# A change to a kernel

A Trainium2 kernel in Tile for eight cores. Each change is traced through the code before it is run; then its result is given, and at the end why.

## The inputs

From the reference program:

~~~python
kernel_name = 'mk_sandwich_d1_jaxref_r4_f5bb2b'
~~~

The reference program's inputs, by name, type and shape, before any split over the cores:

~~~text
L0_attn_x: bfloat16 [8, 512, 256]
L0_attn_Wqk_t: bfloat16 [256, 256]
L0_attn_Wv_t: bfloat16 [256, 256]
L0_attn_Wo_t: bfloat16 [256, 256]
L0_attn_tau_t: bfloat16 [16, 1, 1]
L0_attn_Wqk_c: bfloat16 [256, 256]
L0_attn_Wv_c: bfloat16 [256, 256]
L0_attn_Wo_c: bfloat16 [256, 256]
L0_attn_tau_c: bfloat16 [8, 1, 1]
L0_attn_ln1_w: bfloat16 [256]
L0_attn_ln1_b: bfloat16 [256]
L0_attn_ln2_w: bfloat16 [256]
L0_attn_ln2_b: bfloat16 [256]
L0_attn_gamma1: bfloat16 [256]
L0_attn_gamma2: bfloat16 [256]
L0_ffn_w_router: bfloat16 [256, 8]
L0_ffn_w1: bfloat16 [8, 256, 1024]
L0_ffn_b1: bfloat16 [8, 1024]
L0_ffn_w2: bfloat16 [8, 1024, 256]
L0_ffn_b2: bfloat16 [8, 256]
~~~

## The kernel

This version passes the check below.

~~~python
import concourse.bass as bass
from concourse import mybir
from concourse.libnrt import TRN2_NUM_CORES_PER_NODE as NODE
from concourse.libnrt import PhysicalAddress, get_dma_mask_from_physical, logical_to_physical_core_id
BF = mybir.dt.bfloat16
F = mybir.dt.float32
U32 = mybir.dt.uint32
I16 = mybir.dt.int16
I32 = mybir.dt.int32
ET = mybir.EngineType
A = mybir.AluOpType
AF = mybir.ActivationFunctionType
X = mybir.AxisListType.X
EPS = 1e-5
NSB = 8
WHY = "counts of this core's 512 tokens, bounded by construction"
def phys(logical, node):
    return logical_to_physical_core_id(logical, node, trn_type="TRN2")
def mask(src, dst, node):
    return get_dma_mask_from_physical(phys(src, node), phys(dst, node))
def input_shard_spec():
    return {"L0_attn_x": (("core_a", "core_b", "hbm"), None, None)}
def kernel(tc, ins, outs):
    nc = tc.nc
    def behind(inst, prev):
        tc.add_manual_dep(inst.ins, prev.ins.name, mybir.DependencyInfo(mybir.DependencyClass.NoSync, mybir.DependencyReason.DATA))
    with tc.tile_pool(name="cp", bufs=1) as cp, tc.tile_pool(name="sp", bufs=2) as sp:
        ap_cm = tc.tile_pool(name="ap", bufs=2)
        wp = ap_cm.__enter__()
        pp_cm = tc.tile_pool(name="pp", bufs=1, space=bass.MemoryType.PSUM)
        pp = pp_cm.__enter__()
        n_ps = [0]
        def big(dt=F):
            n_ps[0] += 1
            return pp.tile([128, 1024 if dt == F else 2048], dt, name=f"big{n_ps[0]}", tag="big", bufs=3)
        def sm(dt=F):
            n_ps[0] += 1
            return pp.tile([128, 512 if dt == F else 1024], dt, name=f"sm{n_ps[0]}", tag="sm", bufs=2)
        nc.scalar.preload_act_table_set("natural_log_exp_and_others")
        x = cp.tile([128, 4, 256], BF, name="x")
        nc.sync.dma_start(out=x[:], in_=ins["L0_attn_x"][0].rearrange("(t p) d -> p t d", p=128))
        rows = cp.tile([88, 128], BF, name="rows")
        tau_b = cp.tile([128, 16], BF, name="tau_b")
        nc.sync.dma_start(out=tau_b[:], in_=ins["L0_attn_tau_t"].rearrange("h a b -> (a b h)").partition_broadcast(128))
        for i, n in enumerate(["L0_attn_ln1_w", "L0_attn_ln1_b", "L0_attn_ln2_w", "L0_attn_ln2_b"]):
            nc.sync.dma_start(out=rows[64 + 2 * i : 66 + 2 * i, :], in_=ins[n].rearrange("(k p) -> k p", p=128))
        nc.sync.dma_start(out=rows[0:64, :], in_=ins["L0_ffn_b1"].rearrange("e (m p) -> (e m) p", p=128))
        nc.sync.dma_start(out=rows[72:88, :], in_=ins["L0_ffn_b2"].rearrange("e (k p) -> (e k) p", p=128))
        def loadw(name, dst):
            nc.sync.dma_start(out=dst, in_=ins[name].rearrange("(k p) e -> p k e", p=128))
        wt = wp.tile([128, 2, 512], BF, name="wt", bufs=1)
        loadw("L0_attn_Wqk_t", wt[:, :, 0:256])
        loadw("L0_attn_Wv_t", wt[:, :, 256:512])
        wo_t = wp.tile([128, 2, 264], BF, name="wo_t", bufs=1)
        loadw("L0_attn_Wo_t", wo_t[:, :, 0:256])
        gam = wp.tile([128, 2, 256], BF, name="gam", bufs=1)
        nc.sync.dma_start(out=gam[:, 0, :], in_=ins["L0_attn_gamma1"][:].partition_broadcast(128))
        nc.sync.dma_start(out=gam[:, 1, :], in_=ins["L0_attn_gamma2"][:].partition_broadcast(128))
        wqk_c = wp.tile([128, 2, 256], BF, name="wqk_c", bufs=1)
        loadw("L0_attn_Wqk_c", wqk_c[:])
        wv_c = wp.tile([128, 2, 256], BF, name="wv_c", bufs=1)
        loadw("L0_attn_Wv_c", wv_c[:])
        wo_c = wp.tile([128, 2, 264], BF, name="wo_c", bufs=1)
        loadw("L0_attn_Wo_c", wo_c[:, :, 0:256])
        tauc_b = cp.tile([128, 8], BF, name="tauc_b")
        nc.sync.dma_start(out=tauc_b[:], in_=ins["L0_attn_tau_c"].rearrange("h a b -> (a b h)").partition_broadcast(128))
        wr = cp.tile([128, 2, 8], BF, name="wr")
        loadw("L0_ffn_w_router", wr[:])
        w1 = cp.tile([128, 8, 2, 1024], BF, name="w1")
        w2 = cp.tile([128, 8, 8, 256], BF, name="w2")
        for e in range(8):
            nc.sync.dma_start(out=w1[:, e, :, :], in_=ins["L0_ffn_w1"][e].rearrange("(k p) h -> p k h", p=128))
            nc.sync.dma_start(out=w2[:, e, :, :], in_=ins["L0_ffn_w2"][e].rearrange("(k p) h -> p k h", p=128))
        ident = cp.tile([128, 128], BF, name="ident")
        nc.gpsimd.memset(ident[:], 1.0)
        nc.gpsimd.affine_select(out=ident[:], in_=ident[:], compare_op=A.is_equal, fill=0.0, base=0,
                                pattern=[[-1, 128]], channel_multiplier=1)
        epst = cp.tile([128, 1], F, name="epst")
        nc.gpsimd.memset(epst[:], EPS)
        qA = wp.tile([128, 4, 16, 32], BF, name="qA", bufs=1)
        qB = wp.tile([128, 4, 16, 32], BF, name="qB", bufs=1)
        nc.gpsimd.memset(qA[:, :, :, 16:32], 0.0)
        nc.gpsimd.memset(qA[:, :, :, 19:22], 1.0)
        nc.gpsimd.memset(qB[:, :, :, 16:32], 0.0)
        nc.gpsimd.memset(qB[:, :, :, 16:19], 1.0)
        V = wp.tile([128, 4, 16, 17], BF, name="V", bufs=1)
        nc.gpsimd.memset(V[:, :, :, 16:17], 1.0)
        onesF = wp.tile([128, 128], F, name="onesF", bufs=1)
        nc.gpsimd.memset(onesF[:], 1.0)
        cmask = wp.tile([128, 128], F, name="cmask", bufs=1)
        nc.gpsimd.memset(cmask[:], -1e30)
        for hh in range(4):
            nc.gpsimd.memset(cmask[32 * hh : 32 * hh + 32, 32 * hh : 32 * hh + 32], 0.0)
        iota8 = cp.tile([128, 4, 8], F, name="iota8")
        for e in range(8):
            nc.gpsimd.memset(iota8[:, :, e : e + 1], float(e))
        utri = cp.tile([128, 128], BF, name="utri")
        nc.gpsimd.memset(utri[:], 1.0)
        nc.gpsimd.affine_select(out=utri[:], in_=utri[:], compare_op=A.is_gt, fill=0.0, base=0,
                                pattern=[[1, 128]], channel_multiplier=-1)
        onesB = cp.tile([128, 128], BF, name="onesB")
        nc.gpsimd.memset(onesB[:], 1.0)
        iota1 = cp.tile([128, 512], I16, name="iota1")
        nc.gpsimd.iota(iota1[:], pattern=[[1, 512]], base=0, channel_multiplier=0)
        every = cp.tile([128, 4, 8, 256], BF, name="every")
        xg = cp.tile([128, 2, 2, 1024], BF, name="xg")
        yeb = [cp.tile([128, 2, 1024], BF, name=f"ye{i}") for i in range(2)]
        def stats(src, name):
            mv = cp.tile([128, 4, 2], F, name="mv" + name)
            for t in range(4):
                st = sp.tile([128, 6], F, name="st", tag="st", bufs=4)
                nc.vector.bn_stats(out=st[:], in_=src(t))
                nc.vector.bn_aggr(out=mv[:, t, :], in_=st[:])
            return mv
        def rstd(var, name):
            r = cp.tile([128, 4, 1], F, name="r" + name)
            nc.scalar.activation(r[:], var, AF.Ln, bias=epst[:])
            nc.scalar.activation(r[:], r[:], AF.Exp, scale=-0.5)
            return r
        mv0 = stats(lambda t: x[:, t, :], "0")
        r0 = rstd(mv0[:, :, 1:2], "0")
        var1 = cp.tile([128, 4, 1], F, name="var1")
        nc.vector.tensor_tensor(out=var1[:], in0=mv0[:, :, 1:2], in1=r0[:], op=A.mult)
        nc.vector.tensor_tensor(out=var1[:], in0=var1[:], in1=r0[:], op=A.mult)
        r1 = rstd(var1[:], "1")
        nc.vector.tensor_tensor(out=r1[:], in0=r1[:], in1=r0[:], op=A.mult)
        st16 = cp.tile([128, 16], F, name="st16")
        nc.vector.tensor_scalar(out=st16[:], in0=tau_b[:], scalar1=-0.25, scalar2=1e-30, op0=A.mult, op1=A.max)
        nc.vector.scalar_tensor_tensor(out=st16[:], in0=tau_b[:], scalar=0.25, in1=st16[:], op0=A.mult, op1=A.max)
        nc.scalar.activation(st16[:], st16[:], AF.Ln)
        nc.scalar.activation(st16[:], st16[:], AF.Exp, scale=0.5)
        for k in range(2):
            wv_ = wt[:, k, 0:256].rearrange("p (h d) -> p h d", d=16)
            nc.vector.tensor_tensor(out=wv_, in0=wv_, in1=st16[:].unsqueeze(2).to_broadcast([128, 16, 16]), op=A.mult)
        for k in range(2):
            nc.gpsimd.tensor_tensor(out=wo_t[:, k, 0:256], in0=wo_t[:, k, 0:256], in1=gam[:, 0, :], op=A.mult)
            nc.gpsimd.tensor_tensor(out=wo_c[:, k, 0:256], in0=wo_c[:, k, 0:256], in1=gam[:, 1, :], op=A.mult)
        vec = cp.tile([128, 88], F, name="vec")
        vps = sm(BF)
        nc.tensor.transpose(vps[:, 0:88], rows[:], ident[0:88, 0:88])
        nc.vector.tensor_copy(out=vec[:], in_=vps[:, 0:88])
        xh = wp.tile([128, 4, 256], BF, name="xh", bufs=1)
        for t in range(4):
            nc.vector.tensor_scalar(out=xh[:, t, :], in0=x[:, t, :], scalar1=mv0[:, t, 0:1], scalar2=r1[:, t, :],
                                    op0=A.subtract, op1=A.mult)
        def ln_transpose(src, iw, ib, name):
            lnT = wp.tile([128, 2, 512], BF, name=name, bufs=1)
            for k in range(2):
                ps = sm(BF)
                for t in range(4):
                    nc.tensor.transpose(ps[:, t * 128 : t * 128 + 128], src[:, t, k * 128 : k * 128 + 128], ident[:])
                if iw is None:
                    nc.vector.tensor_copy(out=lnT[:, k, :], in_=ps[:, 0:512])
                else:
                    nc.vector.tensor_scalar(out=lnT[:, k, :], in0=ps[:, 0:512], scalar1=vec[:, iw + k : iw + k + 1],
                                            scalar2=vec[:, ib + k : ib + k + 1], op0=A.mult, op1=A.add)
            return lnT
        lnT = ln_transpose(xh, 64, 66, "lnT")
        q2 = cp.tile([128, 4, 16], F, name="q2")
        for t in range(4):
            ps = sm()
            for k in range(2):
                nc.tensor.matmul(ps[:], lhsT=lnT[:, k, t * 128 : t * 128 + 128], rhs=wt[:, k, :], start=k == 0, stop=k == 1)
            qs = ps[:, 0:256].rearrange("p (h d) -> p h d", d=16)
            nc.scalar.copy(out=qA[:, t, :, 0:16], in_=qs)
            nc.scalar.copy(out=qB[:, t, :, 0:16], in_=qs)
            nc.vector.tensor_copy(out=V[:, t, :, 0:16], in_=ps[:, 256:512].rearrange("p (h d) -> p h d", d=16))
            sq = wp.tile([128, 16, 16], F, name="sq", tag="sq")
            nc.vector.tensor_tensor(out=sq[:], in0=qA[:, t, :, 0:16], in1=qA[:, t, :, 0:16], op=A.mult)
            nc.vector.reduce_sum(out=q2[:, t, :], in_=sq[:], axis=X)
        rem = cp.tile([128, 4, 16], F, name="rem")
        nc.vector.tensor_scalar(out=q2[:], in0=q2[:], scalar1=-0.5, scalar2=None, op0=A.mult)
        nc.vector.tensor_copy(out=qA[:, :, :, 16:17].rearrange("p t h o -> p t (h o)"), in_=q2[:])
        nc.vector.tensor_tensor(out=rem[:], in0=q2[:], in1=qA[:, :, :, 16:17].rearrange("p t h o -> p t (h o)"), op=A.subtract)
        nc.vector.tensor_copy(out=qA[:, :, :, 17:18].rearrange("p t h o -> p t (h o)"), in_=rem[:])
        nc.vector.tensor_tensor(out=rem[:], in0=rem[:], in1=qA[:, :, :, 17:18].rearrange("p t h o -> p t (h o)"), op=A.subtract)
        nc.vector.tensor_copy(out=qA[:, :, :, 18:19].rearrange("p t h o -> p t (h o)"), in_=rem[:])
        nc.vector.tensor_copy(out=qB[:, :, :, 19:22].rearrange("p t h o -> p (t h) o"),
                              in_=qA[:, :, :, 16:19].rearrange("p t h o -> p (t h) o"))
        aT = wp.tile([128, 4, 512], BF, name="aT", bufs=1)
        bT = wp.tile([128, 4, 512], BF, name="bT", bufs=1)
        for gp in range(2):
            for src, dst in ((qA, aT), (qB, bT)):
                ps = sm(BF)
                for gi in range(2):
                    for t in range(4):
                        nc.tensor.transpose(
                            ps[:, gi * 512 + t * 128 : gi * 512 + t * 128 + 128],
                            src[:, t, (2 * gp + gi) * 4 : (2 * gp + gi) * 4 + 4, :].rearrange("p h d -> p (h d)"), ident[:])
                nc.vector.tensor_copy(out=dst[:, 2 * gp : 2 * gp + 2, :].rearrange("p g n -> p (g n)"), in_=ps[:])
        y0h = wp.tile([128, 4, 256], BF, name="y0h", bufs=1)
        y0l = wp.tile([128, 4, 256], BF, name="y0l", bufs=1)
        Xc = cp.tile([128, 4, 8], F, name="Xc")
        XR = cp.tile([128, 4, 8], F, name="XR")
        csb = cp.tile([128, 8], F, name="csb")
        tauc = cp.tile([128, 2], F, name="tauc")
        def side():
            y0 = wp.tile([128, 4, 256], F, name="y0", bufs=1)
            for t in range(4):
                nc.vector.tensor_scalar(out=y0[:, t, :], in0=x[:, t, :], scalar1=mv0[:, t, 0:1], scalar2=r0[:, t, :],
                                        op0=A.subtract, op1=A.mult)
                nc.gpsimd.tensor_copy(out=y0h[:, t, :], in_=y0[:, t, :])
                nc.gpsimd.tensor_tensor(out=y0l[:, t, :], in0=y0[:, t, :], in1=y0h[:, t, :], op=A.subtract)
            nc.gpsimd.memset(xg[:, :, :, 512:1024], 0.0)
            for i in range(2):
                nc.gpsimd.memset(yeb[i][:], 0.0)
            for hh in range(4):
                nc.vector.tensor_scalar(out=tauc[32 * hh : 32 * hh + 32, :], in0=tauc_b[32 * hh : 32 * hh + 32, hh:8:4],
                                        scalar1=2.0 * 512.0 ** -0.5, scalar2=None, op0=A.mult)
            xT = ln_transpose(x, None, None, "xT")
            ps = sm()
            for t in range(4):
                for k in range(2):
                    nc.tensor.matmul(ps[:, t * 8 : t * 8 + 8], lhsT=xT[:, k, t * 128 : t * 128 + 128], rhs=wr[:, k, :],
                                     start=k == 0, stop=k == 1)
            for k in range(2):
                nc.tensor.matmul(ps[:, 32:40], lhsT=onesB[:], rhs=wr[:, k, :], start=k == 0, stop=k == 1)
            nc.vector.tensor_copy(out=csb[:], in_=ps[:, 32:40])
            for t in range(4):
                nc.vector.tensor_scalar(out=XR[:, t, :], in0=csb[:], scalar1=mv0[:, t, 0:1], scalar2=None, op0=A.mult)
            nc.vector.tensor_tensor(out=Xc[:].rearrange("p t e -> p (t e)"), in0=ps[:, 0:32],
                                    in1=XR[:].rearrange("p t e -> p (t e)"), op=A.subtract)
            nc.vector.tensor_tensor(out=XR[:], in0=Xc[:], in1=r0[:].to_broadcast([128, 4, 8]), op=A.mult)
            for w in (wo_t, wo_c):
                wT = wp.tile([128, 2, 256], BF, name="wT", tag="wT")
                ps = sm(BF)
                for k in range(2):
                    for j in range(2):
                        nc.tensor.transpose(ps[:, j * 256 + k * 128 : j * 256 + k * 128 + 128], w[:, k, j * 128 : j * 128 + 128], ident[:])
                nc.vector.tensor_copy(out=wT[:].rearrange("p j d -> p (j d)"), in_=ps[:, 0:512])
                ps = sm()
                for k in range(2):
                    for j in range(2):
                        nc.tensor.matmul(ps[:, k * 8 : k * 8 + 8], lhsT=wT[:, j, k * 128 : k * 128 + 128], rhs=wr[:, j, :],
                                         start=j == 0, stop=j == 1)
                nc.vector.tensor_copy(out=w[:, :, 256:264], in_=ps[:, 0:16].rearrange("p (k e) -> p k e", e=8))
        att = wp.tile([128, 4, 256], BF, name="att", bufs=1)
        for g in range(4):
            if g == 1:
                side()
            av = sm()
            avv = av[:, 0:272].rearrange("p (t h d) -> p t h d", t=4, h=4)
            for hp in range(2):
                Es = []
                for jb in range(4):
                    ps = big()
                    for i in range(2):
                        o = 32 * (2 * hp + i)
                        nc.tensor.matmul(ps[:, i * 512 : i * 512 + 512], lhsT=aT[o : o + 32, g, jb * 128 : jb * 128 + 128],
                                         rhs=bT[o : o + 32, g, :], start=True, stop=True)
                    E = wp.tile([128, 2, 512], BF, name="E", tag="E", bufs=10)
                    nc.scalar.activation(E[:].rearrange("p a n -> p (a n)"), ps[:], AF.Exp, scale=2.0)
                    Es.append(E)
                for i in range(2):
                    for ib in range(4):
                        for jb in range(4):
                            nc.tensor.matmul(avv[:, ib, 2 * hp + i, :], lhsT=Es[jb][:, i, ib * 128 : ib * 128 + 128],
                                             rhs=V[:, jb, 4 * g + 2 * hp + i, :], start=jb == 0, stop=jb == 3)
            rc = wp.tile([128, 4, 4, 1], F, name="rc", tag="rc")
            nc.vector.reciprocal(out=rc[:], in_=avv[:, :, :, 16:17])
            nc.vector.tensor_tensor(out=att[:, :, g * 64 : g * 64 + 64].rearrange("p t (h d) -> p t h d", h=4),
                                    in0=avv[:, :, :, 0:16], in1=rc[:].to_broadcast([128, 4, 4, 16]), op=A.mult)
        def lntiles(name):
            return (cp.tile([128, 4, 2], F, name="mv" + name), cp.tile([128, 4, 1], F, name="r" + name),
                    cp.tile([128, 4, 1], F, name="nm" + name))
        def bn(src, mv, t):
            st = sp.tile([128, 6], F, name="st", tag="st", bufs=4)
            nc.vector.bn_stats(out=st[:], in_=src)
            nc.vector.bn_aggr(out=mv[:, t, :], in_=st[:])
        def rs(h, r, var, scale=1.0):
            hs = slice(2 * h, 2 * h + 2)
            nc.scalar.activation(r[:, hs, :], var[:, hs, :], AF.Ln, bias=epst[:], scale=scale)
            nc.scalar.activation(r[:, hs, :], r[:, hs, :], AF.Exp, scale=-0.5)
        def neg(h, nmr, mean, r):
            hs = slice(2 * h, 2 * h + 2)
            nc.vector.scalar_tensor_tensor(out=nmr[:, hs, :], in0=mean[:, hs, :], scalar=-1.0, in1=r[:, hs, :], op0=A.mult, op1=A.mult)
        Yb = [big(), big()]
        def Yv(t, n=256):
            return Yb[t // 2][:, (t % 2) * 512 : (t % 2) * 512 + n]
        gb = big()
        def warm(n, cols=512):
            for _ in range(n):
                nc.tensor.matmul(gb[:, 512 : 512 + cols], lhsT=ident[:], rhs=wt[:, 0, 0:cols], start=True, stop=True, skip_group_check=True)
        attT = wp.tile([128, 2, 512], BF, name="attT", bufs=1)
        lcT = wp.tile([128, 2, 512], BF, name="lcT", bufs=1)
        qc = wp.tile([128, 4, 256], BF, name="qc", bufs=1)
        GI = wp.tile([128, 2, 128], F, name="GI", bufs=1)
        vT = wp.tile([128, 2, 512], BF, name="vT", bufs=1)
        L = wp.tile([128, 2, 128], F, name="L", bufs=1)
        nmx = cp.tile([128, 2], F, name="nmx")
        Pc = wp.tile([128, 2, 128], BF, name="Pc", bufs=1)
        den = cp.tile([128, 2], F, name="den")
        PW = wp.tile([128, 2, 264], BF, name="PW", bufs=1)
        mv2, r2, nm2 = lntiles("2")
        mv3, r3, nm3 = lntiles("3")
        _, r4, nm4 = lntiles("4")
        lgs = wp.tile([128, 4, 8], F, name="lgs", bufs=1)
        mc = wp.tile([128, 4, 8], F, name="mc", bufs=1)
        mx = cp.tile([128, 4, 8], F, name="mx")
        mi = cp.tile([128, 4, 8], U32, name="mi")
        x1 = cp.tile([128, 4, 256], F, name="x1")
        zh = cp.tile([128, 4, 256], BF, name="zh")
        ss = cp.tile([128, 4, 2, 2, 8], BF, name="ss")
        sf = cp.tile([128, 4, 2, 8], F, name="sf")
        mif = cp.tile([128, 4, 2], F, name="mif")
        nmc = cp.tile([128, 4, 1], F, name="nmc")
        v4 = cp.tile([128, 4, 1], F, name="v4")
        pr = cp.tile([128, 4, 8], F, name="pr")
        ps_ = cp.tile([128, 4, 1], F, name="ps_")
        gw = cp.tile([128, 4, 2], F, name="gw")
        cnti = cp.tile([1, 32], I32, name="cnti")
        cntf = cp.tile([1, 32], F, name="cntf")
        gg = cp.tile([128, 4, 2], F, name="gg")
        sq = ss[:].rearrange("p t a j e -> p t a (j e)")
        def tsl(t):
            return slice(t * 128, t * 128 + 128)
        for k in range(2):
            ps = sm(BF)
            for t in range(4):
                nc.tensor.transpose(ps[:, tsl(t)], att[:, t, k * 128 : k * 128 + 128], ident[:])
            nc.vector.tensor_copy(out=attT[:, k, 0:256], in_=ps[:, 0:256])
            nc.scalar.copy(out=attT[:, k, 256:512], in_=ps[:, 256:512])
            if k == 0:
                for t in range(4):
                    nc.tensor.matmul(Yv(t), lhsT=ident[:], rhs=y0h[:, t, :], start=True, stop=False, skip_group_check=True)
                    nc.tensor.matmul(Yv(t), lhsT=ident[:], rhs=y0l[:, t, :], start=False, stop=False, skip_group_check=True)
                    nc.tensor.matmul(Yv(t, 264), lhsT=attT[:, 0, tsl(t)], rhs=wo_t[:, 0, :], start=False, stop=False, skip_group_check=True)
        ALL = {ET.PE, ET.DVE, ET.Activation}
        with tc.manual_schedule(engines=ALL):
            for t in range(4):
                nc.tensor.matmul(Yv(t, 264), lhsT=attT[:, 1, tsl(t)], rhs=wo_t[:, 1, :], start=False, stop=True, skip_group_check=True)
            warm(4)
            bn(Yv(0), mv2, 0)
            bn(Yv(1), mv2, 1)
            rs(0, r2, mv2[:, :, 1:2])
            bn(Yv(2), mv2, 2)
            neg(0, nm2, mv2[:, :, 0:1], r2)
            bn(Yv(3), mv2, 3)
            tpp = [sm(BF), sm(BF)]
            def norm2(t):
                if t % 2 == 0:
                    nc.vector.tensor_scalar(out=xh[:, t, :], in0=Yv(t), scalar1=mv2[:, t, 0:1], scalar2=r2[:, t, :],
                                            op0=A.subtract, op1=A.mult)
                else:
                    nc.scalar.activation(xh[:, t, :], Yv(t), AF.Identity, scale=r2[:, t, :], bias=nm2[:, t, :])
                for k in range(2):
                    o = k * 256 + t % 2 * 128
                    nc.tensor.transpose(tpp[t // 2][:, o : o + 128], xh[:, t, k * 128 : k * 128 + 128], ident[:])
            def evac2(h):
                nc.vector.tensor_scalar(out=lcT[:, 0, h * 256 : h * 256 + 256], in0=tpp[h][:, 0:256], scalar1=vec[:, 68:69],
                                        scalar2=vec[:, 70:71], op0=A.mult, op1=A.add)
                nc.scalar.activation(lcT[:, 1, h * 256 : h * 256 + 256], tpp[h][:, 256:512], AF.Identity, scale=vec[:, 69:70],
                                     bias=vec[:, 71:72])
            def qk2(h):
                qps = sm()
                for i in range(2):
                    for k in range(2):
                        nc.tensor.matmul(qps[:, i * 256 : i * 256 + 256], lhsT=lcT[:, k, tsl(2 * h + i)], rhs=wqk_c[:, k, :],
                                         start=k == 0, stop=k == 1)
                nc.vector.tensor_copy(out=qc[:, 2 * h, :], in_=qps[:, 0:256])
                nc.scalar.copy(out=qc[:, 2 * h + 1, :], in_=qps[:, 256:512])
            norm2(0)
            norm2(1)
            rs(1, r2, mv2[:, :, 1:2])
            neg(1, nm2, mv2[:, :, 0:1], r2)
            norm2(2)
            norm2(3)
            evac2(0)
            evac2(1)
            qk2(0)
            qk2(1)
            gps = gb[:, 0:256]
            for t in range(4):
                for m in range(2):
                    nc.tensor.matmul(gps[:, tsl(m)], lhsT=qc[:, t, tsl(m)], rhs=qc[:, t, tsl(m)], start=t == 0 and m == 0, stop=t == 3,
                                     skip_group_check=True)
            nc.vector.scalar_tensor_tensor(out=GI[:], in0=gps.rearrange("p (m c) -> p m c", m=2), scalar=-0.5,
                                           in1=ident[:].unsqueeze(1).to_broadcast([128, 2, 128]), op0=A.mult, op1=A.mult)
            vps = [sm(), sm()]
            for m in range(2):
                for k in range(2):
                    nc.tensor.matmul(vps[m][:], lhsT=wv_c[:, k, tsl(m)], rhs=lcT[:, k, :], start=k == 0, stop=k == 1)
                nc.scalar.copy(out=vT[:, m, :], in_=vps[m][:])
                if m == 0:
                    nc.tensor.matmul(gps, lhsT=onesF[:], rhs=GI[:].rearrange("p m c -> p (m c)"), start=False, stop=True,
                                     skip_group_check=True)
            warm(3)
            for m in range(2):
                nc.vector.scalar_tensor_tensor(out=L[:, m, :], in0=gps[:, tsl(m)], scalar=tauc[:, m : m + 1], in1=cmask[:],
                                               op0=A.mult, op1=A.add)
                nc.vector.tensor_reduce(out=nmx[:, m : m + 1], in_=L[:, m, :], axis=X, op=A.max, negate=True)
                nc.scalar.activation(Pc[:, m, :], L[:, m, :], AF.Exp, bias=nmx[:, m : m + 1], accum_out=den[:, m : m + 1])
            for m in range(2):
                nc.vector.reciprocal(out=den[:, m : m + 1], in_=den[:, m : m + 1])
                nc.vector.tensor_scalar(out=Pc[:, m, :], in0=Pc[:, m, :], scalar1=den[:, m : m + 1], scalar2=None, op0=A.mult)
                ps = sm()
                nc.tensor.matmul(ps[:, 0:264], lhsT=Pc[:, m, :], rhs=wo_c[:, m, :], start=True, stop=True)
                if m == 0:
                    nc.scalar.copy(out=PW[:, m, :], in_=ps[:, 0:264])
                else:
                    nc.vector.tensor_copy(out=PW[:, m, 0:128], in_=ps[:, 0:128])
                    nc.scalar.copy(out=PW[:, m, 128:264], in_=ps[:, 128:264])
            for m in range(2):
                for t in range(4):
                    nc.tensor.matmul(Yv(t, 264), lhsT=vT[:, m, tsl(t)], rhs=PW[:, m, :], start=False, stop=m == 1, skip_group_check=True)
            warm(7)
            for t in range(4):
                bn(Yv(t), mv3, t)
                if t % 2 == 1:
                    rs(t // 2, r3, mv3[:, :, 1:2])
            nc.vector.tensor_tensor(out=mc[:], in0=mv3[:, :, 0:1].to_broadcast([128, 4, 8]),
                                    in1=csb[:].unsqueeze(1).to_broadcast([128, 4, 8]), op=A.mult)
            nc.vector.tensor_tensor(out=mc[:], in0=XR[:], in1=mc[:], op=A.subtract)
            for h in range(2):
                hs = slice(2 * h, 2 * h + 2)
                ext = Yb[h][:].rearrange("p (t n) -> p t n", t=2)[:, :, 256:264]
                nc.vector.tensor_tensor(out=mc[:, hs, :], in0=ext, in1=mc[:, hs, :], op=A.add)
            nc.vector.tensor_tensor(out=mc[:], in0=mc[:], in1=r3[:].to_broadcast([128, 4, 8]), op=A.mult)
            nc.vector.tensor_tensor(out=lgs[:], in0=mc[:], in1=Xc[:], op=A.add)
            for t in range(4):
                nc.vector.max(out=mx[:, t, :], in_=lgs[:, t, :])
            for t in range(4):
                nc.vector.max_index(out=mi[:, t, :], in_max=mx[:, t, :], in_values=lgs[:, t, :])
            nc.vector.tensor_copy(out=mif[:], in_=mi[:, :, 0:2])
            ib = mif[:].unsqueeze(3).to_broadcast([128, 4, 2, 8])
            iota8b = iota8[:].unsqueeze(2).to_broadcast([128, 4, 2, 8])
            nc.vector.tensor_tensor(out=ss[:, :, 0, :, :], in0=iota8b, in1=ib, op=A.is_equal)
            nc.vector.tensor_tensor(out=ss[:, :, 1, :, :], in0=iota8b, in1=ib, op=A.is_gt)
            pos = sm()
            pv = pos[:, 0:64].rearrange("p (t a) -> p t a", t=4)
            nc.tensor.matmul(pv, lhsT=utri[:], rhs=sq[:, :, 0, :], start=True, stop=False, skip_group_check=True)
            for i in range(1, 4):
                nc.tensor.matmul(pv[:, i:4, :], lhsT=onesB[:], rhs=sq[:, 0 : 4 - i, 0, :], start=False, stop=False, skip_group_check=True)
            for i in range(4):
                nc.tensor.matmul(pv, lhsT=onesB[:], rhs=sq[:, i, 1, :].unsqueeze(1).to_broadcast([128, 4, 16]), start=False, stop=i == 3,
                                 skip_group_check=True)
            pos2 = sm()
            for i in range(4):
                nc.tensor.matmul(pos2[:, 0:32], lhsT=onesB[:], rhs=ss[:, i].rearrange("p a j e -> p (a j e)"), start=i == 0, stop=i == 3)
            warm(4)
            neg_all = nc.vector.scalar_tensor_tensor(out=nm3[:], in0=mv3[:, :, 0:1], scalar=-1.0, in1=r3[:], op0=A.mult, op1=A.mult)
            nc.vector.tensor_tensor(out=nmc[:], in0=nm3[:], in1=mv0[:, :, 0:1], op=A.subtract)
            sqd = wp.tile([128, 256], F, name="sqd", bufs=1)
            def x1u(t):
                nc.vector.scalar_tensor_tensor(out=x1[:, t, :], in0=Yv(t), scalar=r3[:, t, :], in1=x[:, t, :], op0=A.mult, op1=A.add)
                nc.scalar.activation(sqd[:], x1[:, t, :], AF.Square, bias=nmc[:, t, :], accum_out=v4[:, t, :])
            def zh_(t, act):
                if act:
                    nc.scalar.activation(zh[:, t, :], x1[:, t, :], AF.Identity, scale=r4[:, t, :], bias=nm4[:, t, :])
                else:
                    nc.vector.tensor_scalar(out=zh[:, t, :], in0=x1[:, t, :], scalar1=r4[:, t, :], scalar2=nm4[:, t, :],
                                            op0=A.mult, op1=A.add)
            def nm4_(h):
                hs = slice(2 * h, 2 * h + 2)
                nc.vector.tensor_tensor(out=nm4[:, hs, :], in0=nmc[:, hs, :], in1=r4[:, hs, :], op=A.mult)
            x1u(0)
            x1u(1)
            rs(0, r4, v4, 1.0 / 256)
            nc.vector.tensor_tensor(out=sf[:].rearrange("p t j e -> p t (j e)"), in0=pv, in1=sq[:, :, 0, :], op=A.mult)
            nc.vector.reduce_sum(out=gg[:], in_=sf[:], axis=X)
            P = cp.tile([128, 2, 4, 512], BF, name="P", bufs=1)
            def P_(j, t):
                nc.vector.tensor_scalar(out=P[:, j, t, :], in0=iota1[:], scalar1=gg[:, t, j : j + 1], scalar2=None, op0=A.is_equal)
            x1u(2)
            x1u(3)
            rs(1, r4, v4, 1.0 / 256)
            nm4_(0)
            zh_(0, True)
            P_(0, 0)
            P_(0, 1)
            nm4_(1)
            zh_(1, True)
            zh_(2, False)
            P_(0, 2)
            zh_(3, True)
            P_(0, 3)
            nc.vector.tensor_copy(out=cntf[:], in_=pos2[0:1, 0:32])
            nc.vector.tensor_tensor(out=cnti[:, 8:16], in0=cntf[:, 0:8], in1=cntf[:, 8:16], op=A.add)
            nc.vector.tensor_scalar(out=cnti[:, 8:16], in0=cnti[:, 8:16], scalar1=1.0, scalar2=None, op0=A.max)
            nc.vector.tensor_copy(out=cnti[:, 0:8], in_=cntf[:, 0:8])
            nc.vector.tensor_copy(out=cnti[:, 16:32], in_=cntf[:, 16:32])
            P_(1, 0)
            P_(1, 1)
            nc.vector.tensor_tensor(out=pr[:], in0=mx[:], in1=mx[:, :, 0:1].to_broadcast([128, 4, 8]), op=A.subtract)
            nc.vector.tensor_tensor(out=pr[:], in0=pr[:], in1=r4[:].to_broadcast([128, 4, 8]), op=A.mult)
            last_exp = nc.scalar.activation(pr[:], pr[:], AF.Exp)
            nc.scalar.preload_act_table_set("gelu_apprx_tanh_and_others")
            P_(1, 2)
            P_(1, 3)
        pp_cm.__exit__(None, None, None)
        ap_cm.__exit__(None, None, None)
        ap_cm = tc.tile_pool(name="fw", bufs=2, reuse_waits="tile")
        wp = ap_cm.__enter__()
        pp_cm = tc.tile_pool(name="fp", bufs=1, space=bass.MemoryType.PSUM, reuse_waits="tile")
        fp = pp_cm.__enter__()
        def ft(tag, bufs, dt=F):
            n_ps[0] += 1
            return fp.tile([128, 512 if dt == F else 1024], dt, name=f"f{n_ps[0]}", tag=tag, bufs=bufs)
        def regs(lo, engines, mn, mx_):
            return nc.values_load_multi_w_load_instructions(cnti[0:1, lo : lo + 8], engines=engines, min_val=mn, max_val=mx_,
                                                            skip_runtime_bounds_check_because=WHY)[1]
        Pw = wp.tile([128, 2, 4, 512], BF, name="Pw", bufs=1)
        with tc.manual_schedule(engines=ALL):
            cT_ = regs(8, [ET.PE, ET.Activation, ET.DVE], 1, 512)
            cA = regs(0, [ET.DVE], 0, 512)
            sA = regs(16, [ET.DVE], 0, 512)
            sB = regs(24, [ET.DVE], 0, 512)
            shp = {}
            for key, eng in (("pe", nc.tensor), ("act", nc.scalar), ("dve", nc.vector)):
                shp[key] = [eng.shape_register(e) for e in range(8)]
                for e0 in range(0, 8, 4):
                    eng.move_shape(shp[key][e0 : e0 + 4], [[(1, cT_[e])] for e in range(e0, e0 + 4)])
            gx = [ft("h", 4) for _ in range(4)]
            for j in range(2):
                for t in range(4):
                    for k in range(2):
                        nc.tensor.matmul(gx[2 * j + k][:], lhsT=zh[:, t, k * 128 : k * 128 + 128], rhs=P[:, j, t, :], start=t == 0, stop=t == 3)
                if j == 0:
                    nc.scalar.copy(out=xg[:, 1, 0, 0:512], in_=gx[1][:])
                    nc.vector.tensor_copy(out=xg[:, 0, 0, 0:512], in_=gx[0][:])
                else:
                    for k in range(2):
                        nc.scalar.copy(out=xg[:, k, 1, 256:512], in_=gx[2 + k][:, 256:512])
                        nc.vector.tensor_copy(out=xg[:, k, 1, 0:256], in_=gx[2 + k][:, 0:256])
            nc.vector.reduce_sum(out=ps_[:], in_=pr[:], axis=X)
            nc.vector.reciprocal(out=ps_[:], in_=ps_[:])
            nc.vector.tensor_tensor(out=gw[:], in0=pr[:, :, 0:2], in1=ps_[:].to_broadcast([128, 4, 2]), op=A.mult)
        for t in range(4):
            nc.gpsimd.tensor_scalar(out=x1[:, t, :], in0=x1[:, t, :], scalar1=nm3[:, t, :], scalar2=None, op0=A.add)
        for j in range(2):
            for t in range(4):
                nc.gpsimd.tensor_scalar(out=Pw[:, j, t, :], in0=iota1[:], scalar1=gg[:, t, j : j + 1], scalar2=gw[:, t, j : j + 1],
                                        op0=A.is_equal, op1=A.mult)
        PT = wp.tile([128, NSB, 512], BF, name="PTs", bufs=1)
        yS = wp.tile([128, 2, 2, 1024], BF, name="yS", bufs=1)
        xes, hTs, ypss = {}, {}, {}
        def take(e):
            xes[e] = wp.tile([128, 2, 1024], BF, name="xe", tag="xe", bufs=3)
            nc.vector.tensor_copy(out=xes[e][:, :, 0:512], in_=xg[:, :, 0, bass.ds(sA[e], 512)])
            nc.vector.tensor_copy(out=xes[e][:, :, bass.ds(cA[e], 512)], in_=xg[:, :, 1, bass.ds(sB[e], 512)])
        def ffn1(e, m):
            if m == 0:
                hTs[e] = wp.tile([128, 8, 512], BF, name="hT", tag="hT", bufs=2)
            pe, ac = shp["pe"][e], shp["act"][e]
            ps = ft("h", 4)
            for k in range(2):
                nc.tensor.matmul(ps[:].shape_from_register(pe), lhsT=w1[:, e, k, m * 128 : m * 128 + 128],
                                 rhs=xes[e][:, k, 0:512].shape_from_register(pe), start=k == 0, stop=k == 1)
            return nc.scalar.activation(hTs[e][:, m, :].shape_from_register(ac), ps[:].shape_from_register(ac), AF.Gelu_apprx_tanh,
                                        bias=vec[:, e * 8 + m : e * 8 + m + 1])
        def ffn2(e, k, ms):
            if 0 in ms:
                ypss[e, k] = ft("y", 2)
            yps, pe, dv = ypss[e, k], shp["pe"][e], shp["dve"][e]
            for m in ms:
                nc.tensor.matmul(yps[:].shape_from_register(pe), lhsT=w2[:, e, m, k * 128 : k * 128 + 128],
                                 rhs=hTs[e][:, m, :].shape_from_register(pe), start=m == 0, stop=m == 7)
            if 7 in ms:
                nc.vector.tensor_scalar(out=yeb[e % 2][:, k, 0:512].shape_from_register(dv), in0=yps[:].shape_from_register(dv),
                                        scalar1=vec[:, 72 + e * 2 + k : 73 + e * 2 + k], scalar2=None, op0=A.add)
        def give(e, k0, k1):
            nc.vector.tensor_copy(out=yS[:, k0:k1, 0, bass.ds(sA[e], 512)], in_=yeb[e % 2][:, k0:k1, 0:512])
            nc.vector.tensor_copy(out=yS[:, k0:k1, 1, bass.ds(sB[e], 512)], in_=yeb[e % 2][:, k0:k1, bass.ds(cA[e], 512)])
        def pt(sb):
            tp = ft("t", 2, BF)
            for i in range(4):
                nc.tensor.transpose(tp[:, i * 128 : i * 128 + 128], Pw[:, sb // 4, i, sb % 4 * 128 : sb % 4 * 128 + 128], ident[:])
            nc.vector.tensor_copy(out=PT[:, sb, :], in_=tp[:, 0:512])
        ysb = wp.tile([128, NSB, 256], BF, name="ysb", bufs=1)
        mv5, r5, nm5 = lntiles("5")
        mine = wp.tile([128, 4, 256], BF, name="mine", bufs=1)
        f5 = wp.tile([128, 4, 256], F, name="f5", bufs=1)
        with tc.manual_schedule(engines={ET.PE, ET.DVE}):
            take(0)
            take(1)
            for m in range(8):
                ffn1(0, m)
            for e in range(8):
                for s in range(8):
                    if e < 7:
                        last_gelu = ffn1(e + 1, s)
                    ffn2(e, s // 4, range(s % 4 * 2, s % 4 * 2 + 2))
                    if e == 7 and s == 3:
                        give(7, 0, 1)
                    if s == 3 and e < 6:
                        take(e + 2)
                give(e, 0 if e < 7 else 1, 2)
                if 3 <= e <= 6:
                    pt(2 * (e - 3))
                    pt(2 * (e - 3) + 1)
            lnexp = nc.scalar.preload_act_table_set("natural_log_exp_and_others")
            behind(lnexp, last_gelu)
            tps = [ft("h", 4, BF) for _ in range(4)]
            for k in range(2):
                for sb in range(NSB):
                    o = sb % 2 * 256 + k * 128
                    nc.tensor.transpose(tps[sb // 2][:, o : o + 128], yS[:, k, sb // 4, sb % 4 * 128 : sb % 4 * 128 + 128], ident[:])
            for q in range(4):
                dst = ysb[:, 2 * q : 2 * q + 2, :].rearrange("p s c -> p (s c)")
                if q % 2 == 0:
                    nc.vector.tensor_copy(out=dst, in_=tps[q][:, 0:512])
                else:
                    nc.scalar.copy(out=dst, in_=tps[q][:, 0:512])
            opss = []
            for t in range(4):
                ops = ft("y" if t < 2 else "t", 2)
                opss.append(ops)
                for sb in range(NSB):
                    nc.tensor.matmul(ops[:, 0:256], lhsT=PT[:, sb, t * 128 : t * 128 + 128], rhs=ysb[:, sb, :],
                                     start=sb == 0, stop=sb == NSB - 1)
            def st5(t):
                st = sp.tile([128, 6], F, name="st", tag="st", bufs=4)
                nc.vector.bn_stats(out=st[:], in_=opss[t][:, 0:256])
                nc.vector.bn_aggr(out=mv5[:, t, :], in_=st[:])
                behind(nc.scalar.activation(r5[:, t, :], mv5[:, t, 1:2], AF.Ln, bias=epst[:]), lnexp)
                nc.scalar.activation(r5[:, t, :], r5[:, t, :], AF.Exp, scale=-0.5)
            def nrm5(t):
                nc.vector.scalar_tensor_tensor(out=nm5[:, t, :], in0=mv5[:, t, 0:1], scalar=-1.0, in1=r5[:, t, :], op0=A.mult, op1=A.mult)
                nc.scalar.activation(f5[:, t, :], opss[t][:, 0:256], AF.Identity, scale=r5[:, t, :], bias=nm5[:, t, :])
            def add5(t):
                nc.vector.tensor_tensor(out=mine[:, t, :], in0=f5[:, t, :], in1=x1[:, t, :], op=A.add)
            st5(0)
            nrm5(0)
            st5(1)
            add5(0)
            nrm5(1)
            st5(2)
            add5(1)
            nrm5(2)
            st5(3)
            add5(2)
            nc.vector.tensor_scalar(out=f5[:, 3, :], in0=opss[3][:, 0:256], scalar1=mv5[:, 3, 0:1], scalar2=None, op0=A.subtract)
            nc.vector.scalar_tensor_tensor(out=mine[:, 3, :], in0=f5[:, 3, :], scalar=r5[:, 3, :], in1=x1[:, 3, :], op0=A.mult, op1=A.add)
        with tc.collective(replica_groups=[list(range(8))], shared_outs=[every[:]], sems=4) as cc:
            for arm in tc.SwitchCoreId([ET.Pool, ET.SP], n=2 * NODE):
                core, node = arm.logical % 8, arm.node_id_4
                base = arm.logical - core
                dst = PhysicalAddress.from_phys(phys(base, node))
                for t in range(4):
                    cc.remote_dma(every[:, t, core, :], mine[:, t, :], remote_sem=cc.sems[t], pid=dst.pnc, routing_id=dst.rid,
                                  dma_engine_mask=mask(base + core, base, node))
                    if core == 0:
                        cc.wait_inc(cc.sems[t], sum(mask(base + c, base, node).bit_count() for c in range(8)), acquire=[every[:, t]])
                        nc.sync.dma_start(out=outs[0][:, t * 128 : t * 128 + 128, :].rearrange("r p d -> p r d"), in_=every[:, t])
        pp_cm.__exit__(None, None, None)
        ap_cm.__exit__(None, None, None)
~~~

## The check

Each version is built for the chip and then run in the instruction-level simulator with its race detector on. The run must end, and the outputs must be finite and agree with the reference within bounds. A version can fail by a data race, a semaphore race, a deadlock, NaN or inf, wrong values, a read of memory that it has not written, or a refusal by the build. The simulator fills memory that was never written with NaN and refuses most reads of bytes that still belong to an earlier tile. Tile gives a tile its slot at its first write; tiles of one tag take their slots in the order in which the code first writes them, while other ready work may be reordered; a deadlock over slots is found when the kernel is built.

## Change 1, to the kernel above

~~~diff
--- before.py
+++ after.py
@@ -329,7 +329,7 @@
         with tc.manual_schedule(engines=ALL):
             for t in range(4):
                 nc.tensor.matmul(Yv(t, 264), lhsT=attT[:, 1, tsl(t)], rhs=wo_t[:, 1, :], start=False, stop=True, skip_group_check=True)
-            warm(4)
+            warm(6)
             bn(Yv(0), mv2, 0)
             bn(Yv(1), mv2, 1)
             rs(0, r2, mv2[:, :, 1:2])
@@ -361,10 +361,12 @@
                 nc.scalar.copy(out=qc[:, 2 * h + 1, :], in_=qps[:, 256:512])
             norm2(0)
             norm2(1)
+            warm(3)
             rs(1, r2, mv2[:, :, 1:2])
             neg(1, nm2, mv2[:, :, 0:1], r2)
             norm2(2)
             norm2(3)
+            warm(1)
             evac2(0)
             evac2(1)
             qk2(0)
@@ -384,7 +386,7 @@
                 if m == 0:
                     nc.tensor.matmul(gps, lhsT=onesF[:], rhs=GI[:].rearrange("p m c -> p (m c)"), start=False, stop=True,
                                      skip_group_check=True)
-            warm(3)
+            warm(6)
             for m in range(2):
                 nc.vector.scalar_tensor_tensor(out=L[:, m, :], in0=gps[:, tsl(m)], scalar=tauc[:, m : m + 1], in1=cmask[:],
                                                op0=A.mult, op1=A.add)
@@ -400,14 +402,39 @@
                 else:
                     nc.vector.tensor_copy(out=PW[:, m, 0:128], in_=ps[:, 0:128])
                     nc.scalar.copy(out=PW[:, m, 128:264], in_=ps[:, 128:264])
+            warm(1)
             for m in range(2):
                 for t in range(4):
                     nc.tensor.matmul(Yv(t, 264), lhsT=vT[:, m, tsl(t)], rhs=PW[:, m, :], start=False, stop=m == 1, skip_group_check=True)
-            warm(7)
-            for t in range(4):
-                bn(Yv(t), mv3, t)
-                if t % 2 == 1:
-                    rs(t // 2, r3, mv3[:, :, 1:2])
+            warm(9)
+            sqd = wp.tile([128, 256], F, name="sqd", bufs=1)
+            def x1u(t):
+                nc.vector.scalar_tensor_tensor(out=x1[:, t, :], in0=Yv(t), scalar=r3[:, t, :], in1=x[:, t, :], op0=A.mult, op1=A.add)
+            def sq4(t):
+                nc.scalar.activation(sqd[:], x1[:, t, :], AF.Square, bias=nmc[:, t, :], accum_out=v4[:, t, :])
+            def zh_(t):
+                nc.scalar.activation(zh[:, t, :], x1[:, t, :], AF.Identity, scale=r4[:, t, :], bias=nm4[:, t, :])
+            def half4(h):
+                hs = slice(2 * h, 2 * h + 2)
+                neg(h, nm3, mv3[:, :, 0:1], r3)
+                nc.vector.tensor_tensor(out=nmc[:, hs, :], in0=nm3[:, hs, :], in1=mv0[:, hs, 0:1], op=A.subtract)
+            def nm4_(h):
+                hs = slice(2 * h, 2 * h + 2)
+                nc.vector.tensor_tensor(out=nm4[:, hs, :], in0=nmc[:, hs, :], in1=r4[:, hs, :], op=A.mult)
+            bn(Yv(0), mv3, 0)
+            bn(Yv(1), mv3, 1)
+            rs(0, r3, mv3[:, :, 1:2])
+            bn(Yv(2), mv3, 2)
+            half4(0)
+            bn(Yv(3), mv3, 3)
+            rs(1, r3, mv3[:, :, 1:2])
+            x1u(0)
+            x1u(1)
+            sq4(0)
+            sq4(1)
+            rs(0, r4, v4, 1.0 / 256)
+            zh_(0)
+            zh_(1)
             nc.vector.tensor_tensor(out=mc[:], in0=mv3[:, :, 0:1].to_broadcast([128, 4, 8]),
                                     in1=csb[:].unsqueeze(1).to_broadcast([128, 4, 8]), op=A.mult)
             nc.vector.tensor_tensor(out=mc[:], in0=XR[:], in1=mc[:], op=A.subtract)
@@ -417,10 +444,13 @@
                 nc.vector.tensor_tensor(out=mc[:, hs, :], in0=ext, in1=mc[:, hs, :], op=A.add)
             nc.vector.tensor_tensor(out=mc[:], in0=mc[:], in1=r3[:].to_broadcast([128, 4, 8]), op=A.mult)
             nc.vector.tensor_tensor(out=lgs[:], in0=mc[:], in1=Xc[:], op=A.add)
+            half4(1)
             for t in range(4):
                 nc.vector.max(out=mx[:, t, :], in_=lgs[:, t, :])
             for t in range(4):
                 nc.vector.max_index(out=mi[:, t, :], in_max=mx[:, t, :], in_values=lgs[:, t, :])
+            nm4_(0)
+            x1u(2)
             nc.vector.tensor_copy(out=mif[:], in_=mi[:, :, 0:2])
             ib = mif[:].unsqueeze(3).to_broadcast([128, 4, 2, 8])
             iota8b = iota8[:].unsqueeze(2).to_broadcast([128, 4, 2, 8])
@@ -438,55 +468,31 @@
             for i in range(4):
                 nc.tensor.matmul(pos2[:, 0:32], lhsT=onesB[:], rhs=ss[:, i].rearrange("p a j e -> p (a j e)"), start=i == 0, stop=i == 3)
             warm(4)
-            neg_all = nc.vector.scalar_tensor_tensor(out=nm3[:], in0=mv3[:, :, 0:1], scalar=-1.0, in1=r3[:], op0=A.mult, op1=A.mult)
-            nc.vector.tensor_tensor(out=nmc[:], in0=nm3[:], in1=mv0[:, :, 0:1], op=A.subtract)
-            sqd = wp.tile([128, 256], F, name="sqd", bufs=1)
-            def x1u(t):
-                nc.vector.scalar_tensor_tensor(out=x1[:, t, :], in0=Yv(t), scalar=r3[:, t, :], in1=x[:, t, :], op0=A.mult, op1=A.add)
-                nc.scalar.activation(sqd[:], x1[:, t, :], AF.Square, bias=nmc[:, t, :], accum_out=v4[:, t, :])
-            def zh_(t, act):
-                if act:
-                    nc.scalar.activation(zh[:, t, :], x1[:, t, :], AF.Identity, scale=r4[:, t, :], bias=nm4[:, t, :])
-                else:
-                    nc.vector.tensor_scalar(out=zh[:, t, :], in0=x1[:, t, :], scalar1=r4[:, t, :], scalar2=nm4[:, t, :],
-                                            op0=A.mult, op1=A.add)
-            def nm4_(h):
-                hs = slice(2 * h, 2 * h + 2)
-                nc.vector.tensor_tensor(out=nm4[:, hs, :], in0=nmc[:, hs, :], in1=r4[:, hs, :], op=A.mult)
-            x1u(0)
-            x1u(1)
-            rs(0, r4, v4, 1.0 / 256)
+            x1u(3)
+            sq4(2)
+            sq4(3)
+            rs(1, r4, v4, 1.0 / 256)
+            zh_(2)
+            zh_(3)
             nc.vector.tensor_tensor(out=sf[:].rearrange("p t j e -> p t (j e)"), in0=pv, in1=sq[:, :, 0, :], op=A.mult)
             nc.vector.reduce_sum(out=gg[:], in_=sf[:], axis=X)
             P = cp.tile([128, 2, 4, 512], BF, name="P", bufs=1)
             def P_(j, t):
                 nc.vector.tensor_scalar(out=P[:, j, t, :], in0=iota1[:], scalar1=gg[:, t, j : j + 1], scalar2=None, op0=A.is_equal)
-            x1u(2)
-            x1u(3)
-            rs(1, r4, v4, 1.0 / 256)
-            nm4_(0)
-            zh_(0, True)
-            P_(0, 0)
-            P_(0, 1)
+            for t in range(4):
+                P_(0, t)
             nm4_(1)
-            zh_(1, True)
-            zh_(2, False)
-            P_(0, 2)
-            zh_(3, True)
-            P_(0, 3)
             nc.vector.tensor_copy(out=cntf[:], in_=pos2[0:1, 0:32])
             nc.vector.tensor_tensor(out=cnti[:, 8:16], in0=cntf[:, 0:8], in1=cntf[:, 8:16], op=A.add)
             nc.vector.tensor_scalar(out=cnti[:, 8:16], in0=cnti[:, 8:16], scalar1=1.0, scalar2=None, op0=A.max)
             nc.vector.tensor_copy(out=cnti[:, 0:8], in_=cntf[:, 0:8])
             nc.vector.tensor_copy(out=cnti[:, 16:32], in_=cntf[:, 16:32])
-            P_(1, 0)
-            P_(1, 1)
+            for t in range(4):
+                P_(1, t)
             nc.vector.tensor_tensor(out=pr[:], in0=mx[:], in1=mx[:, :, 0:1].to_broadcast([128, 4, 8]), op=A.subtract)
             nc.vector.tensor_tensor(out=pr[:], in0=pr[:], in1=r4[:].to_broadcast([128, 4, 8]), op=A.mult)
             last_exp = nc.scalar.activation(pr[:], pr[:], AF.Exp)
             nc.scalar.preload_act_table_set("gelu_apprx_tanh_and_others")
-            P_(1, 2)
-            P_(1, 3)
         pp_cm.__exit__(None, None, None)
         ap_cm.__exit__(None, None, None)
         ap_cm = tc.tile_pool(name="fw", bufs=2, reuse_waits="tile")
@@ -522,15 +528,6 @@
                     for k in range(2):
                         nc.scalar.copy(out=xg[:, k, 1, 256:512], in_=gx[2 + k][:, 256:512])
                         nc.vector.tensor_copy(out=xg[:, k, 1, 0:256], in_=gx[2 + k][:, 0:256])
-            nc.vector.reduce_sum(out=ps_[:], in_=pr[:], axis=X)
-            nc.vector.reciprocal(out=ps_[:], in_=ps_[:])
-            nc.vector.tensor_tensor(out=gw[:], in0=pr[:, :, 0:2], in1=ps_[:].to_broadcast([128, 4, 2]), op=A.mult)
-        for t in range(4):
-            nc.gpsimd.tensor_scalar(out=x1[:, t, :], in0=x1[:, t, :], scalar1=nm3[:, t, :], scalar2=None, op0=A.add)
-        for j in range(2):
-            for t in range(4):
-                nc.gpsimd.tensor_scalar(out=Pw[:, j, t, :], in0=iota1[:], scalar1=gg[:, t, j : j + 1], scalar2=gw[:, t, j : j + 1],
-                                        op0=A.is_equal, op1=A.mult)
         PT = wp.tile([128, NSB, 512], BF, name="PTs", bufs=1)
         yS = wp.tile([128, 2, 2, 1024], BF, name="yS", bufs=1)
         xes, hTs, ypss = {}, {}, {}
@@ -572,7 +569,16 @@
         f5 = wp.tile([128, 4, 256], F, name="f5", bufs=1)
         with tc.manual_schedule(engines={ET.PE, ET.DVE}):
             take(0)
+            nc.vector.reduce_sum(out=ps_[:], in_=pr[:], axis=X)
+            nc.vector.reciprocal(out=ps_[:], in_=ps_[:])
+            nc.vector.tensor_tensor(out=gw[:], in0=pr[:, :, 0:2], in1=ps_[:].to_broadcast([128, 4, 2]), op=A.mult)
             take(1)
+            for j in range(2):
+                for t in range(4):
+                    nc.gpsimd.tensor_scalar(out=Pw[:, j, t, :], in0=iota1[:], scalar1=gg[:, t, j : j + 1], scalar2=gw[:, t, j : j + 1],
+                                            op0=A.is_equal, op1=A.mult)
+            for t in range(4):
+                nc.gpsimd.tensor_scalar(out=x1[:, t, :], in0=x1[:, t, :], scalar1=nm3[:, t, :], scalar2=None, op0=A.add)
             for m in range(8):
                 ffn1(0, m)
             for e in range(8):
~~~

### Trace

1. The hunks in order.
 - `warm(4)` becomes `warm(6)`, and new `warm(3)`, `warm(1)`, `warm(6)`, `warm(1)` and `warm(9)` follow. They touch PSUM `gb[:, 512:1024]` and read `ident` and `wt`.
 - The norm-3/4 block is rewritten. `x1u` loses its Square, which becomes `sq4`. `zh_` is now ScalarE only. `half4` replaces `neg_all`, and `nm4_` is kept. Calls for half 0 move ahead of the router logits. The tiles are `mv3`, `r3`, `nm3`, `nmc`, `x1`, `sqd`, `v4`, `r4`, `nm4`, `zh`.
 - After `max_index`, `nm4_(0)` and `x1u(2)` are added, with `half4(1)` before the `max` loop.
 - After the counting matmuls come `x1u(3)`, `sq4(2)`, `sq4(3)`, `rs(1, r4...)`, `zh_(2)` and `zh_(3)`. Then come the four `P_(0, t)`, `nm4_(1)`, the counts and the four `P_(1, t)`.
 - The `ps_`/`gw` block and the Pool operations on `x1` and `Pw` move into the last manual schedule, around `take(0)` and `take(1)`.

2. Warm matmuls. Can they hurt the Gram sums in `gps = gb[:, 0:256]`? A `big` tile is 1024 fp32, or 4096 bytes, so two banks. Columns 0 to 255 lie in the first bank and 512 to 1023 in the second. The PSUM page of the Trainium skill says that a `start` clears bits only in the bank holding the output. The accumulation left open, `start=False` onto `gps` with `onesF`, is in the first bank, so the added `warm` calls leave it alone. Each writes 512 columns, one bank. `ident` and `wt` are written long before, and `wp` is still open. Nothing reads `gb[:, 512:]`. Closed.

3. The half-0 chain. `bn(Yv(0), mv3, 0)` and `bn(Yv(1), mv3, 1)` fill `mv3[:, 0:2, :]`. `rs(0, r3, mv3[:, :, 1:2])` slices 0:2 and writes `r3[:, 0:2]`. `half4(0)` calls `neg(0, nm3, ...)`, which writes `nm3[:, 0:2]`, then `nmc[:, 0:2]` from `nm3` and `mv0`. `x1u(0)` reads `Yv(0)`, `r3[:, 0]` and `x`, and writes `x1[:, 0]`; `x1u(1)` does the same for t=1. `sq4(0)` reads `x1[:, 0]` and `nmc[:, 0]`, both written, and gives `v4[:, 0]`; `sq4(1)` gives `v4[:, 1]`. `rs(0, r4, v4, 1.0 / 256)` reads `v4[:, 0:2]` and writes `r4[:, 0:2]`. Up to here every read has an earlier writer.

4. The next line is `zh_(0)`. Its body is `nc.scalar.activation(zh[:, t, :], x1[:, t, :], AF.Identity, scale=r4[:, t, :], bias=nm4[:, t, :])`. It reads `x1[:, 0]` (step 3), `r4[:, 0]` (step 3) and `nm4[:, 0, :]`. Who writes `nm4[:, 0, :]` before this?
 - `nm4` comes from `_, r4, nm4 = lntiles("4")`, which only calls `cp.tile(...)`. No memset follows.
 - The only writer in the kernel is `nm4_(h)`, through `nc.vector.tensor_tensor(out=nm4[:, hs, :], ...)`.
 - `nm4_(0)` is called after the `max_index` loop, many lines below `zh_(0)` and `zh_(1)`.
 - In the version before, `nm4_(0)` stood directly before `zh_(0, True)`, and `nm4_(1)` before `zh_(1, True)`, `zh_(2, False)` and `zh_(3, True)`.

5. Could the dependency tracking still run the writer first? Dependencies come from access history in the order of the code. At `zh_(0)` the history of `nm4` holds no write, so no read-after-write edge can form. When `nm4_(0)` is met, it sees an earlier reader and gets a write-after-read edge, which places it behind `zh_(0)` and `zh_(1)`. ScalarE and VectorE are both under `manual_schedule(engines=ALL)`, so the written order is kept on each. The order is therefore fixed the wrong way: the bias is read first on every schedule. `cp` has one buffer, and `nm4` has its own name and tag, so no earlier tile under that name supplied these bytes.

6. The half-1 trip. `half4(1)` writes `nm3[:, 2:4]` and `nmc[:, 2:4]` after `rs(1, r3...)`. `x1u(2)` and `x1u(3)` follow, then `sq4(2)`, `sq4(3)` and `rs(1, r4...)`. `zh_(2)` then reads `nm4[:, 2, :]`, whose writer `nm4_(1)` stands after the four `P_(0, t)`. The same fault occurs for t=2 and t=3, so all four token tiles are hit.

7. Does the rest of the rewrite add an earlier fault? `neg_all` is used nowhere else. `sqd` is allocated above `sq4`. The logits read the full `r3` and `mv3`, finished by `rs(1, r3...)` and the four `bn` calls. `cntf` reads `pos2` after its four matmuls. No slot of tag `sm` changes its order of first write: `pos` and `pos2` still come last.

8. Moved gate block. `pr` holds the exponentials from `last_exp`. `reduce_sum` into `ps_`, the reciprocal and `gw` now sit after `take(0)`. The Pool loop reading `gw[:, t, j : j + 1]` follows them in the code, and `pt` reads `Pw` later still. The Pool operation `x1 += nm3` comes after every `zh_` and `sq4` read of `x1`, and before `add5`. Pool operands are all SBUF. Closed.

9. What the bad read does. ScalarE takes a [128,1] bias from bytes of `nm4` that nothing has written, at the fourth ScalarE call after `sq4(0)` counting it. The tile has no first write at that point, so even its slot is unsettled when it is read. Were the read let through, NaN would reach `zh`, then `gx` and every expert. The read itself comes before any such value. How the builder treats a tile read before its first write is not printed, so a refusal at build time stays a smaller possibility.

10. Weighing. The one fault found is certain on every schedule: `zh_` reads `nm4` ahead of `nm4_`, in both halves. The warm matmuls, `half4` and the moved gate block all close. The forecast is a failure as a read of never-written memory at `zh_(0)`, with NaN as the downstream form.

Verdict before the run: it reads memory that it has not written, or goes out of bounds (chance of passing: 3 in 100).

### Result

The version read memory that it had not written, or went out of bounds.

~~~text
concourse.bass_interp.WorkerFailure: Worker process crashed during simulation: 1 (exit code 1), 2 (exit code 1), 3 (exit code 1), 4 (exit code 1), 5 (exit code 1), 6 (exit code 1), 7 (exit code 1), 8 (exit code 1)
Worker 1 raised RuntimeError: Attempt to read data for sbuf tensor nm4_875 (id: 118) accessed memory that's uninitialized
(The other workers' errors are in this exception's `raised`, and on stderr.)
~~~

## Trying a fix

Steps 4 to 6 found this fault: `sbuf tensor nm4_875 (id: 118)` in Worker 1's RuntimeError is the `nm4` tile read as bias by `zh_(0)`. The unwritten bias also affects `zh_(1)`, `zh_(2)` and `zh_(3)`, so both pairs of calls must follow their `nm4_` writer.

~~~diff
--- before.py
+++ after.py
@@ -434,6 +434,4 @@
             sq4(1)
             rs(0, r4, v4, 1.0 / 256)
-            zh_(0)
-            zh_(1)
             nc.vector.tensor_tensor(out=mc[:], in0=mv3[:, :, 0:1].to_broadcast([128, 4, 8]),
                                     in1=csb[:].unsqueeze(1).to_broadcast([128, 4, 8]), op=A.mult)
@@ -451,4 +449,6 @@
                 nc.vector.max_index(out=mi[:, t, :], in_max=mx[:, t, :], in_values=lgs[:, t, :])
             nm4_(0)
+            zh_(0)
+            zh_(1)
             x1u(2)
             nc.vector.tensor_copy(out=mif[:], in_=mi[:, :, 0:2])
@@ -473,6 +473,4 @@
             sq4(3)
             rs(1, r4, v4, 1.0 / 256)
-            zh_(2)
-            zh_(3)
             nc.vector.tensor_tensor(out=sf[:].rearrange("p t j e -> p t (j e)"), in0=pv, in1=sq[:, :, 0, :], op=A.mult)
             nc.vector.reduce_sum(out=gg[:], in_=sf[:], axis=X)
@@ -483,4 +481,6 @@
                 P_(0, t)
             nm4_(1)
+            zh_(2)
+            zh_(3)
             nc.vector.tensor_copy(out=cntf[:], in_=pos2[0:1, 0:32])
             nc.vector.tensor_tensor(out=cnti[:, 8:16], in0=cntf[:, 0:8], in1=cntf[:, 8:16], op=A.add)
~~~

Each `zh_` pair now follows the write of its half of `nm4`, so all four biases are defined. No ScalarE call lies in either stretch crossed, so the order on ScalarE, VectorE and TensorE stays that of the change. No tile or byte is added, and the new waits form no cycle. The remaining risk is a fault in the moved gate and Pool block that the first stop hid; steps 7 and 8 found none there. Chance of passing: 91 in 100.

The patched version passed the check.

The run confirms that writing each half of `nm4` before its `zh_` pair lets this version pass; it was not run on a chip. The patch cures the fault. It gives up the calls' early place ahead of the router logits, so `zh_(0)` and `zh_(1)` now wait for `nm4_(0)`. Another place to mend is to move each `nm4_` call up before its pair, changing the VectorE order. Neither half was tested alone.

## Why change 1 failed

The rule that decides the case comes from the check's own terms and the order of the code: a tile read as a bias must be written before it is read, and a read-after-write edge drawn from the access history can only tie a read to a write that stands above it.

What protected these lines before the change was the written order: `nm4_(0)` stood before `zh_(0, True)`, and `nm4_(1)` before the other three.

On a chip the bias would be whatever bytes lay there. By the code, `zh` and the expert inputs would be wrong, so this is harm and not merely a checker's objection (not run).

The trace in hindsight. The forecast was right, by the right cause. Step 4 decided it by asking who writes `nm4` before `zh_(0)`; step 6 rightly extended it to the second half.

Step 1 is false in calling the later `warm(6)` and `warm(9)` new: they replace `warm(3)` and `warm(7)`. Step 9 is false in its count: "at the fourth ScalarE call after `sq4(0)` counting it". The calls are `sq4(0)`, `sq4(1)`, the Ln and Exp of `rs(0, r4...)`, then `zh_(0)`: the fifth.

Step 9's doubt about a refusal at build time is settled: the version built and stopped in simulation. Step 5's account of dependency edges leans on builder behaviour described but not printed as code; the result agrees with it. The patched version leaves the warm matmuls and the moved gate block untouched and passes, agreeing with steps 2 and 8 in the simulator.

To carry over. When a change moves a call to an earlier place in the code, inside a manually ordered block or not, list every operand inside the helper's body, scale and bias included, and find each one's writer above the new call site.
